# Attention-weighted graph message passing with windowed segment sums and node update

A Trainium2 kernel in raw Bass, and a series of changes to it. Each change is traced through the code, then its result is given.

The kernel normalises the node rows, builds the row tables `p_tab` and `q_tab` in DRAM, streams the edges in groups of 20 tiles of 128, and then updates the nodes in blocks. For each quarter of a group, as the code calls a run of four tiles, the tensor engine multiplies a one-hot window plus edge features by `q_win` into one of banks 0 to 4, the vector engine adds the gathered rows, and the scalar engine applies Silu. A running maximum feeds the softmax weights in `ps_w`, and one-hot matmuls into `ps_part` give the sums that the vector engine adds to `acc`. A flag computed from `bad` and `bad1` selects a general path when some edge's destination lies outside its group's window or a group's window starts before that of the group ahead of it. Each engine runs its own program in one block, and semaphores with cumulative counts order the engines.

## The inputs

The reference program's inputs, by name, type and shape:

~~~text
x: float32 [6250, 64]
src: int32 [206250]
dst: int32 [206250]
edge_attr_32: float32 [206250, 32]
L0_gnn_W1: float32 [160, 64]
L0_gnn_b1: float32 [64]
L0_gnn_W2: float32 [64, 64]
L0_gnn_b2: float32 [64]
L0_gnn_Wa1: float32 [160, 64]
L0_gnn_ba1: float32 [64]
L0_gnn_Wa2: float32 [64, 1]
L0_gnn_ba2: float32 [1]
L0_gnn_Wu1: float32 [128, 64]
L0_gnn_bu1: float32 [64]
L0_gnn_Wu2: float32 [64, 64]
L0_gnn_bu2: float32 [64]
~~~

## The kernel

This version passes the check below. Parts that the changes do not touch are left out, as marked.

~~~python
import concourse.bass as bass
from concourse import mybir
from contextlib import ExitStack
N_EDGES = 206250
EDGE_TILES = 20
F32 = mybir.dt.float32
I32 = mybir.dt.int32
ALU = mybir.AluOpType
ACT = mybir.ActivationFunctionType
AX = mybir.AxisListType
def build(nc, x, src, dst, dst_row, efT, W1, b1, W2, b2, Wa1, ba1, Wa2, ba2, Wu1, bu1, Wu2, bu2, out):
    N, D = x.shape
    DE, C = efT.shape
    U = W2.shape[0]
    E = N_EDGES
    P = 128
    H2 = 2 * U
    U1 = U + 1
    TG = EDGE_TILES
    GE = TG * P
    NG = -(-C // GE)
    LAST = NG - 1
    TQ = 4
    NQ = TG // TQ
    TL = (C - LAST * GE) // P
    DUP = C - E
    WIN = P - DE
    NT = -(-N // P)
    NP = NT * P
    LT = N - (NT - 1) * P
    NBT = 4
    NB = NT // NBT
    NPAIR = (NT + 1) // 2
    UT = 8
    UB = NT // UT
    RING = 6
    ACT_ODD = 6
# ... lines 38 to 40 left out
    PIECES = [(0, 4 * NBT), (4 * NBT, 8 * NBT), (8 * NBT, NT)]
    EPS = 1e-5
    LOW = -3.0e38
    p_tab = nc.dram_tensor("p_tab", (N, H2), F32).ap()
    q_tab = nc.dram_tensor("q_tab", (N, H2), F32).ap()
    ctx = ExitStack()
    with ctx:
        def sb(name, shape, dt=F32):
            return ctx.enter_context(nc.sbuf_tensor(name, shape, dt))
        def sem(name):
            return ctx.enter_context(nc.semaphore(name))
        def flat(t):
            return t[:].rearrange("p a b -> p (a b)")
# ... lines 54 to 122 left out
        hot_g = s2[:, 1].rearrange("p t u -> p (t u)")[:, 0:TG * P].rearrange("p (t n) -> p t n", t=TG)
        bank = [ctx.enter_context(nc.psum_tensor(f"bank{i}", [P, 512], F32)) for i in range(8)]
        ps_z = bank[0:NQ]
        ps_small = bank[5]
        ps_part = bank[6]
        ps_w = ps_small[:, 2 * P:2 * P + TG]
        iota_c = bank[7][:, 0:P]
        wa2c = bank[7][:, P:P + U]
        bu2c = bank[7][:, 2 * P:2 * P + D]
        ps_hT = bank[0:2]
        ps_p = [[bank[2], bank[3]], [bank[4], bank[6]]]
        ps_ww = bank[5]
        ps_u = [bank[3], bank[4], bank[0], bank[1], bank[2]]
        ps_zall = bank[0][:, 0:1]
        ps_y = [bank[6], bank[7]]
        (zeroed, blank, ident_ok, const_ok, w_ld, w_ld2, first_ld, x_ok, low_ok, dve_step) = (
            sem(n) for n in ("zeroed", "blank", "ident_ok", "const_ok", "w_ld", "w_ld2", "first_ld", "x_ok", "low_ok", "dve_step"))
        xc_ok, sq_ok, std_ok, ww_done, ww_ok, scale_ok = (
            sem(n) for n in ("xc_ok", "sq_ok", "std_ok", "ww_done", "ww_ok", "scale_ok"))
        x_ld = [sem(f"x_ld{h}") for h in range(len(PIECES))]
        (base_ok, baseB_done, baseB_ok, var_ok, hn_ok, hT_done, h_ok, p_done, p_act, p_dve, q_done, q_ok) = (
            sem(n) for n in ("base_ok", "baseB_done", "baseB_ok", "var_ok", "hn_ok", "hT_done", "h_ok",
                             "p_done", "p_act", "p_dve", "q_done", "q_ok"))
        row_st = [sem(f"row_st{i}") for i in range(RING)]
        ef_ld = [sem("ef_ld0"), sem("ef_ld1")]
        src_ld = [sem("src_ld0"), sem("src_ld1")]
        dst_ld, dst_b_ld = sem("dst_ld"), sem("dst_b_ld")
        win_ld = [sem("win_ld0"), sem("win_ld1")]
        gath = [[sem(f"gath{a}{q}") for q in range(NQ)] for a in range(2)]
        (row_ok, rel_ok, hot_ok, abs_ok, comb_ok) = (sem(n) for n in ("row_ok", "rel_ok", "hot_ok", "abs_ok", "comb_ok"))
        (z_done, z_ok, silu_ok, s_ok, lg_ok, qmax_ok, qmaxB_ok, top_ok, negm_ok) = (
            sem(n) for n in ("z_done", "z_ok", "silu_ok", "s_ok", "lg_ok", "qmax_ok", "qmaxB_ok", "top_ok", "negm_ok"))
        (w_ok, wm_ok, v_ok, part_done, acc_ok, ref_ok) = (
            sem(n) for n in ("w_ok", "wm_ok", "v_ok", "part_done", "acc_ok", "ref_ok"))
        (bad_ok, misfit_ok, flag_ok) = (sem(n) for n in ("bad_ok", "misfit_ok", "flag_ok"))
        (ws_ok, zp_ok, refx_ok, scaled_ok, zall_done, zall_ok, rz_ok) = (
            sem(n) for n in ("ws_ok", "zp_ok", "refx_ok", "scaled_ok", "zall_done", "zall_ok", "rz_ok"))
        (u_done, su_ok, y_done, y_ok) = (
            sem(n) for n in ("u_done", "su_ok", "y_done", "y_ok"))
        out_st = [sem("out_st0"), sem("out_st1")]
        (g_start, g_ld, g_gath, g_z, g_zok, g_th, g_pmax, g_maxT, g_gmax, g_maxB, g_negm, g_w, g_v, g_hot, g_part,
         g_acc, g_step) = (
            sem("g_" + n) for n in ("start", "ld", "gath", "z", "zok", "th", "pmax", "maxT", "gmax", "maxB", "negm",
                                    "w", "v", "hot", "part", "acc", "step"))
        turn = sem("turn")
        g_acc0, g_dve, g_silu, g_rel = sem("g_acc0"), sem("g_dve"), sem("g_silu"), sem("g_rel")
        g_zp, g_zall, g_zsum, g_rz, g_scale = (sem("g_" + n) for n in ("zp", "zall", "zsum", "rz", "scale"))
        def wait(eng, s, n):
            if not (isinstance(n, int) and n <= 0):
                eng.wait_ge(s, n)
        def groups(eng, body):
            for g in range(NG):
                body(g, g % 2)
        def tiles_of(b):
            return NBT if b < NB else 1
        def units(b):
            return UT if b < UB else 1
        def rows_of(b):
            return P if b < UB else U
        def by_act(b):
            return 2 * max(0, min(b + 1, ACT_ODD)) + max(0, b + 1 - ACT_ODD)
        def by_dve(b):
            return max(0, min(b + 1, NB) - ACT_ODD)
        def written_before(i):
            return 16 * (i // RING)
        def rows_stored(eng, fills):
            for k in range(RING):
                eng.wait_ge(row_st[k], 16 * len(range(k, fills, RING)))
        def is_last(g):
            return isinstance(g, int) and g == LAST
        def following(g):
            return tuple(g + k if not isinstance(g, int) or g + k <= LAST else None for k in (1, 2))
        def tiles(g):
            return TL if is_last(g) else TG
        def per(a, g, n):
            return (g - a) * (n // 2) + n
        def halves(t):
            return t.rearrange("p (t h u) -> p t h u", t=TQ, h=2)
        def silu_rows(a, q):
            return s2[:, a, q * TQ:(q + 1) * TQ, :].rearrange("p t (h u) -> p t h u", h=2)[:, :, :, 0:U]
        def load_window(eng, g, a):
            node = eng.value_load(base_i[0:1, bass.ds(g, 1)], min_val=0, max_val=N - WIN)
            eng.dma_start(q_win[0:WIN, a, :], q_tab[bass.ds(node, WIN), :]).then_inc(win_ld[a], 16)
        def load_ef(eng, g, a, s):
            T = tiles(g)
            eng.dma_start(comb[WIN:P, a, 0:T * P], efT[:, bass.ds(g * GE, T * P)]).then_inc(s, 16)
        def load_dst_b(eng, g):
            T = tiles(g)
            eng.dma_start(dst_b[:, 0:T * P], dst_row[:, bass.ds(g * GE, T * P)].broadcast_to([WIN, T * P])).then_inc(dst_b_ld, 16)
        x_t = x[0:(NT - 1) * P, :].rearrange("(t p) d -> p t d", p=P)
        p_t = p_tab[0:(NT - 1) * P, :].rearrange("(t p) d -> p t d", p=P)
        q_t = q_tab[0:(NT - 1) * P, :].rearrange("(t p) d -> p t d", p=P)
        out_t = out[0:(NT - 1) * P, :].rearrange("(t p) d -> p t d", p=P)
        WS = 16 * (2 * 2 + 4 + 2 + 3 + 1 + 4)
        block = ctx.enter_context(nc.Block())
        @block.sync
        def _(sp):
# ... lines 220 to 224 left out
            with nc.allow_non_contiguous_dma(reason="one dst of each group"):
                sp.dma_start(first_i[:, 0:LAST], dst_row[:, 0:LAST * GE].rearrange("a (g e) -> a g e", e=GE)[:, :, 0]).then_inc(first_ld, 16)
            sp.dma_start(first_i[:, LAST:NG], dst_row[:, LAST * GE:LAST * GE + 1]).then_inc(first_ld, 16)
            sp.dma_start(src_all[:, 0:TG], src[:, 0:TG]).then_inc(src_ld[0], 16)
            sp.dma_start(src_all[:, TG:C // P], src[:, TG:C // P]).then_inc(src_ld[1], 16)
            sp.dma_start(dst_i, dst).then_inc(dst_ld, 16)
            load_dst_b(sp, 0)
            for a in range(2):
                sp.dma_start(q_win[WIN:P, a, 0:U], W1[2 * D:2 * D + DE, :]).then_inc(w_ld2, 16)
                sp.dma_start(q_win[WIN:P, a, U:H2], Wa1[2 * D:2 * D + DE, :]).then_inc(w_ld2, 16)
            sp.dma_start(wa2[:], Wa2.rearrange("a b -> b a").broadcast_to([P, U])).then_inc(w_ld2, 16)
            sp.dma_start(ba2c[:], ba2[None, :].broadcast_to([P, 1])).then_inc(w_ld2, 16)
# ... lines 237 to 250 left out
            def store_rows(tab, tab_t, b, i):
                if b < NB:
                    sp.dma_start(tab_t[:, b * NBT:(b + 1) * NBT, :], rows[:, i % RING, :, :]).then_inc(row_st[i % RING], 16)
                else:
                    sp.dma_start(tab[(NT - 1) * P:N, :], rows[0:LT, i % RING, 0, :]).then_inc(row_st[i % RING], 16)
# ... lines 256 to 271 left out
            def load_group(g, a):
                nxt2 = following(g)[1]
                if nxt2 is not None:
                    sp.wait_ge(abs_ok, 2 * g + 4)
                    load_dst_b(sp, nxt2)
                    sp.wait_ge(z_done, (g + 1) * NQ)
                    load_ef(sp, nxt2, a, ef_ld[a])
                    load_window(sp, nxt2, a)
# ... lines 280 to 306 left out
            def gather(g, a):
                if g < 2:
                    pool.wait_ge(src_ld[g], 16)
                for q in range(tiles(g) // TQ):
                    if not (isinstance(g, int) and g < 2):
                        pool.wait_ge(z_ok, (g - 2) * NQ + q + 1)
                    for t in range(q * TQ, (q + 1) * TQ):
                        pool.indirect_dma_start(p_rows[:, a, t * H2:(t + 1) * H2], None, p_tab,
                                                bass.IndirectOffsetOnAxis(src_all[:, g * TG + t:g * TG + t + 1], 0)).then_inc(gath[a][q], 16)
# ... lines 316 to 338 left out
        def _(act):
# ... lines 340 to 349 left out
            def square(h):
                ts = slice(*PIECES[h])
                act.wait_ge(xc_ok, h + 1)
                nc.scalar.activation(sq[:, ts, :], xc[:, ts, :], ACT.Square).then_inc(sq_ok, 1)
            def root(count, t0, t1):
                act.wait_ge(var_ok, count)
                nc.scalar.activation(stat[:, 3, t0:t1], stat[:, 0, t0:t1], ACT.Sqrt).then_inc(std_ok, 1)
            def node_rows(b):
                act.wait_ge(hT_done, b + 1)
                n = (tiles_of(b) + 1) // 2 * P
                nc.scalar.activation(hP[:, 2 * b * P:2 * b * P + n], ps_hT[b % 2][:, 0:n], ACT.Relu).then_inc(h_ok, 1)
            def take_p(b):
                act.wait_ge(p_done, b + 1)
                wait(act, row_st[b % RING], written_before(b))
                for j in range(min(2 if b < ACT_ODD else 1, tiles_of(b))):
                    n = (tiles_of(b) + 1) // 2
                    nc.scalar.activation(rows[:, b % RING, j:tiles_of(b):2, :], ps_p[b % 2][j][:, 0:n * H2].rearrange("p (k u) -> p k u", u=H2),
                                         ACT.Copy).then_inc(p_act, 1)
# ... lines 368 to 379 left out
            HALF = [(0, 2 * TQ * P), (2 * TQ * P, TG * P)]
            def one_hot_abs(g, a, k):
                c0, c1 = HALF[k][0], min(HALF[k][1], tiles(g) * P)
                if k == 0:
                    act.wait_ge(dst_b_ld, 16 * (g + 1))
                    wait(act, z_done, (g - 1) * NQ)
                nc.scalar.activation(comb[0:WIN, a, c0:c1], dst_b[:, c0:c1], ACT.Abs, bias=row_of[0:WIN, bass.ds(g, 1)]).then_inc(abs_ok, 1)
            def one_hot_relu(g, a, k):
                c0, c1 = HALF[k][0], min(HALF[k][1], tiles(g) * P)
                act.wait_ge(abs_ok, 2 * g + k + 1)
                nc.scalar.activation(comb[0:WIN, a, c0:c1], comb[0:WIN, a, c0:c1], ACT.Relu, scale=-1.0, bias=ones[0:WIN, 0:1]).then_inc(comb_ok, 1)
# ... lines 391 to 405 left out
            def group(g, a):
                nxt2 = following(g)[1]
                if is_last(g):
                    weights(g - 1, 1 - a)
                for q in range(tiles(g) // TQ):
                    act.wait_ge(z_ok, g * NQ + q + 1)
                    nc.scalar.activation(silu_rows(a, q), halves(ps_z[q][:]), ACT.Silu).then_inc(silu_ok, 1)
                    if q == 2:
                        if g > 0 and not is_last(g):
                            weights(g - 1, 1 - a)
                        if nxt2 is not None:
                            one_hot_abs(nxt2, a, 0)
                    if q == 3 and nxt2 is not None:
                        one_hot_relu(nxt2, a, 0)
                    if q == 4 and nxt2 is not None:
                        one_hot_abs(nxt2, a, 1)
                        one_hot_relu(nxt2, a, 1)
# ... lines 423 to 426 left out
            for b in range(UB + 1):
                c = slice(b * UT * P, (b * UT + units(b)) * P)
                nc.scalar.activation(ref[:, c], ref[:, c], ACT.Exp, bias=last_neg[0:U1, :]).then_inc(refx_ok, 1)
            act.wait_ge(flag_ok, 1)
            misfit = act.value_load(flag[0:1, 0:1], min_val=0, max_val=1)
            with act.If(misfit == 1):
                def group_any(g):
                    for q in range(tiles(g) // TQ):
                        act.wait_ge(g_zok, g * NQ + q + 1)
                        nc.scalar.activation(silu_rows(0, q), halves(ps_z[q % 2][:]), ACT.Silu).then_inc(g_th, 1)
                    act.wait_ge(g_negm, g + 1)
                    nc.scalar.activation(ps_w[:, 0:tiles(g)], lgb[:, 0:tiles(g)], ACT.Exp, bias=neg_max[:, 1:2]).then_inc(g_w, 1)
                    nc.scalar.activation(fade[:, 0:1], neg_max[:, 0:1], ACT.Exp, scale=-1.0, bias=neg_max[:, 1:2]).then_inc(g_w, 1)
                group_any(0)
                with act.Fori(1, LAST) as g:
                    group_any(g)
                group_any(LAST)
            for b in range(UB + 1):
                n = (units(b) + 1) // 2 * P
                act.wait_ge(u_done, b + 1)
                wait(act, y_done, b - 1)
                nc.scalar.activation(su[0:rows_of(b), b % 2, 0:n], ps_u[b % 5][0:rows_of(b), 0:n], ACT.Silu, bias=bu1c[0:rows_of(b), :]).then_inc(su_ok, 1)
        @block.tensor
        def _(pe):
            pe.wait_ge(ident_ok, 1)
            pe.wait_ge(w_ld, 128)
            def transpose_rows(b):
                pe.wait_ge(hn_ok, min(b // NBT, 2) + 1)
                wait(pe, h_ok, b - 1)
                for k in range((tiles_of(b) + 1) // 2):
                    pair = xc[:, 4 * b + 2 * k:4 * b + 2 * k + 2, :].rearrange("p t d -> p (t d)")
                    last = nc.tensor.transpose(ps_hT[b % 2][:, k * P:(k + 1) * P], pair, ident[:])
                last.then_inc(hT_done, 1)
            def table_rows(b, w, done):
                for t in range(tiles_of(b)):
                    k, half = t // 2, slice(t % 2 * D, (t % 2 + 1) * D)
                    last = nc.tensor.matmul(ps_p[b % 2][t % 2][:, k * H2:(k + 1) * H2], hP[half, (2 * b + k) * P:(2 * b + k + 1) * P], w[half, :],
                                            start=True, stop=True)
                last.then_inc(done, 1)
            transpose_rows(0)
            for b in range(NB + 1):
# ... lines 468 to 473 left out
                if b == 9:
                    pe.wait_ge(base_ok, 1)
                    nc.tensor.matmul(ps_small[:, 0:NG], ones[0:1, :], base_f[:], start=True, stop=True).then_inc(baseB_done, 1)
            for b in range(NB + 1):
                if b == 0:
# ... lines 479 to 483 left out
            pe.wait_ge(baseB_ok, 1)
            nc.tensor.transpose(ps_ww[0:U, 0:U1], w2e[:], ident[0:U1, 0:U1]).then_inc(ww_done, 1)
            pe.wait_ge(ww_ok, 1)
            nc.tensor.matmul(ps_ww[0:U1, 0:U], w2T[:], wu1a[:], start=True, stop=True).then_inc(ww_done, 1)
            pe.wait_ge(ww_ok, 2)
            pe.wait_ge(q_ok, NB + 1)
            def zmm(g, a, q):
                if q == 0:
                    pe.wait_ge(ef_ld[a], per(a, g, 16))
                    pe.wait_ge(win_ld[a], per(a, g, 16))
                wait(pe, silu_ok, (g - 1) * NQ + q + 1)
                if q in (0, 2):
                    pe.wait_ge(comb_ok, 2 * g + 1 + q // 2)
                for t in range(q * TQ, (q + 1) * TQ):
                    last = nc.tensor.matmul(ps_z[q][:, (t % TQ) * H2:(t % TQ + 1) * H2], comb[:, a, t * P:(t + 1) * P], q_win[:, a, :],
                                            start=True, stop=True)
                last.then_inc(z_done, 1)
            def sums(g):
                pe.wait_ge(v_ok, g + 1)
                pe.wait_ge(hot_ok, 2 * g + 2)
                wait(pe, acc_ok, g)
                T = tiles(g)
                if g == 1:
                    pe.wait_ge(bad_ok, 1)
                    nc.tensor.transpose(ps_part[0:1, P:2 * P], bad[:, 2:3], ident[:])
                for t in range(T):
                    last = nc.tensor.matmul(ps_part[0:U1, 0:WIN], v[:, t, :], hot[:, t * WIN:(t + 1) * WIN], start=(t == 0), stop=(t == T - 1))
                last.then_inc(part_done, 1)
            def group(g, a):
                nxt = following(g)[0]
                late = not (isinstance(g, int) and g == 0)
                quarters = range(tiles(nxt) // TQ) if nxt is not None else []
                for q in [q for q in (0,) if q in quarters]:
                    zmm(nxt, 1 - a, q)
                for q in [q for q in (1, 2) if q in quarters]:
                    zmm(nxt, 1 - a, q)
                if late:
                    sums(g - 1)
                for q in [q for q in (3, 4) if q in quarters]:
                    zmm(nxt, 1 - a, q)
            def own_part(b):
                n = (units(b) + 1) // 2 * P
                wait(pe, su_ok, b - 4)
                nc.tensor.matmul(ps_u[b % 5][0:rows_of(b), 0:n], wu1d[:, 0:rows_of(b)], hP[:, b * UT // 2 * P:b * UT // 2 * P + n], start=True, stop=False)
            for q in range(NQ):
                zmm(0, 0, q)
            groups(pe, group)
# ... lines 531 to 533 left out
            pe.wait_ge(zp_ok, 1)
            pe.wait_ge(silu_ok, LAST * NQ + TL // TQ)
            nc.tensor.matmul(ps_zall, ones[:], zp[:], start=True, stop=True).then_inc(zall_done, 1)
            sums(LAST)
            pe.wait_ge(flag_ok, 1)
            misfit = pe.value_load(flag[0:1, 0:1], min_val=0, max_val=1)
            with pe.If(misfit == 1):
                def group_any(g):
                    pe.wait_ge(g_ld, (g + 1) * 48)
                    T = tiles(g)
# ... lines 544 to 550 left out
                    pe.wait_ge(g_pmax, g + 1)
                    nc.tensor.transpose(ps_small[0:1, 0:P], pmax[:], ident[:]).then_inc(g_maxT, 1)
                    pe.wait_ge(g_gmax, g + 1)
                    nc.tensor.matmul(ps_small[:, 0:1], ones[0:1, :], gmax[:], start=True, stop=True).then_inc(g_maxB, 1)
                    pe.wait_ge(g_v, g + 1)
                    def tile_sums(i):
                        pe.wait_ge(g_hot, i + 1)
                        for t in range(T):
                            last = nc.tensor.matmul(ps_part[0:U1, 0:P], v[:, t, :], hot_g[:, t, :], start=(t == 0), stop=(t == T - 1))
                        last.then_inc(g_part, 1)
# ... lines 561 to 567 left out
                pe.wait_ge(g_zp, 1)
                nc.tensor.matmul(ps_zall, ones[:], zp[:], start=True, stop=True).then_inc(g_zall, 1)
                pe.wait_ge(g_scale, 1)
            pe.wait_ge(scale_ok, 1)
            def aggregate(b):
                n = (units(b) + 1) // 2
                pe.wait_ge(scaled_ok, b + 1)
                for j in range(min(2, units(b))):
                    cols = acc[:, b * UT * P:(b * UT + units(b)) * P].rearrange("p (t n) -> p t n", n=P)[:, j::2, :]
                    last = nc.tensor.matmul(ps_u[b % 5][j * U:(j + 1) * U, 0:n * P].rearrange("p (t n) -> p t n", n=P), wws[:], cols,
                                            start=False, stop=True)
                last.then_inc(u_done, 1)
            def new_rows(b):
                pe.wait_ge(su_ok, b + 1)
                wait(pe, y_ok, b - 1)
                for k in range((units(b) + 1) // 2):
                    n = D * min(2, units(b) - 2 * k)
                    last = nc.tensor.matmul(ps_y[b % 2][:, k * P:k * P + n], su[0:n, b % 2, k * P:(k + 1) * P], wu2d[0:n, 0:n], start=True, stop=True)
                last.then_inc(y_done, 1)
            own_part(2)
            for b in range(UB + 1):
                aggregate(b)
                if 3 + b <= UB:
                    own_part(3 + b)
                if b > 0:
                    new_rows(b - 1)
            new_rows(UB)
        @block.vector
        def _(dve):
            steps = [0]
            def chain(ins):
                steps[0] += 1
                ins.then_inc(dve_step, 1)
                dve.wait_ge(dve_step, steps[0])
            var, std, inv, t1, t2, scale = (stat[:, i, :] for i in (0, 3, 4, 1, 2, 5))
            def centre(h):
                ts, big = slice(*PIECES[h]), [P, PIECES[h][1] - PIECES[h][0], D]
                dve.wait_ge(x_ld[h], 32 if h == 2 else 16)
                chain(nc.vector.tensor_reduce(stat[:, 0, ts], x_sb[:, ts, :], AX.X, ALU.add))
                chain(nc.vector.tensor_scalar(stat[:, 1, ts], stat[:, 0, ts], 1.0 / D, None, ALU.mult))
                nc.vector.tensor_tensor(xc[:, ts, :], x_sb[:, ts, :], stat[:, 1, ts].unsqueeze(2).broadcast_to(big), ALU.subtract).then_inc(xc_ok, 1)
            def variance(h):
                ts = slice(*PIECES[h])
                dve.wait_ge(sq_ok, h + 1)
                chain(nc.vector.tensor_reduce(stat[:, 2, ts], sq[:, ts, :], AX.X, ALU.add))
                nc.vector.tensor_scalar(var[:, ts], stat[:, 2, ts], 1.0 / D, EPS, ALU.mult, ALU.add).then_inc(var_ok, 1)
            def inverse_root(count, a, b):
                ts = slice(a, b)
                dve.wait_ge(std_ok, count)
                chain(nc.vector.reciprocal(inv[:, ts], std[:, ts]))
                chain(nc.vector.tensor_tensor(t1[:, ts], var[:, ts], inv[:, ts], ALU.mult))
                chain(nc.vector.tensor_tensor(t2[:, ts], t1[:, ts], inv[:, ts], ALU.mult))
                chain(nc.vector.tensor_scalar(t1[:, ts], t2[:, ts], -0.5, 1.5, ALU.mult, ALU.add))
                chain(nc.vector.tensor_tensor(scale[:, ts], inv[:, ts], t1[:, ts], ALU.mult))
            def normalise(h):
                ts, big = slice(*PIECES[h]), [P, PIECES[h][1] - PIECES[h][0], D]
                nc.vector.tensor_tensor(xc[:, ts, :], xc[:, ts, :], scale[:, ts].unsqueeze(2).broadcast_to(big), ALU.mult).then_inc(hn_ok, 1)
            def take_p(b):
                dve.wait_ge(p_done, b + 1)
                wait(dve, row_st[b % RING], written_before(b))
                nc.vector.tensor_copy(rows[:, b % RING, 1::2, :], ps_p[b % 2][1][:, 0:2 * H2].rearrange("p (k u) -> p k u", u=H2)).then_inc(p_dve, 1)
# ... lines 629 to 650 left out
            chain(nc.vector.tensor_scalar(base_f[:], first_f[:], float(N - WIN), None, ALU.min))
            nc.vector.tensor_copy(base_i[:], base_f[:]).then_inc(base_ok, 1)
            for b in range(ACT_ODD, NB):
                take_p(b)
            dve.wait_ge(baseB_done, 1)
            dve.wait_ge(const_ok, 4)
            nc.vector.tensor_scalar(row_of[:], ps_small[:, 0:NG], -1.0, row_no[:], ALU.mult, ALU.add).then_inc(row_ok, 1)
            nc.vector.tensor_copy(base[:], ps_small[:, 0:NG]).then_inc(baseB_ok, 1)
            dve.wait_ge(w_ld2, WS)
            for b in range(NB + 1):
# ... lines 661 to 663 left out
            CG = LAST * TG
            nc.vector.tensor_tensor(rel[:, 0:CG].rearrange("p (g t) -> p g t", t=TG), dst_i[:, 0:CG].rearrange("p (g t) -> p g t", t=TG),
                                    base[:, 0:LAST].unsqueeze(2).broadcast_to([P, LAST, TG]), ALU.subtract).then_inc(rel_ok, 1)
            nc.vector.tensor_scalar(rel[:, CG:CG + TL], dst_i[:, CG:CG + TL], base[:, LAST:NG], None, ALU.subtract).then_inc(rel_ok, 1)
            dve.wait_ge(ww_done, 1)
            nc.vector.tensor_copy(w2T[:], ps_ww[0:U, 0:U1]).then_inc(ww_ok, 1)
            chain(nc.vector.tensor_copy(wa2c, wa2[:]))
            chain(nc.vector.tensor_copy(bu2c, bu2b[:]))
            chain(nc.vector.tensor_copy(iota_c, iota[:]))
            dve.wait_ge(ww_done, 2)
            nc.vector.tensor_copy(ww[:], ps_ww[0:U1, 0:U]).then_inc(ww_ok, 1)
            nc.vector.memset(zp[:], 0.0)
            rows_stored(dve, 2 * (NB + 1))
            chain(nc.vector.memset(s2[:, :, :, U:U1], 1.0))
            def worst_fit():
                dve.wait_ge(rel_ok, 2)
                chain(nc.vector.tensor_tensor(back[:, 0:LAST], base_f[:, 0:LAST], base_f[:, 1:NG], ALU.subtract))
                chain(nc.vector.tensor_reduce(bad1[:, 0:1], back[:, 0:LAST], AX.X, ALU.max))
                chain(nc.vector.tensor_reduce(bad[:, 0:1], rel[:], AX.X, ALU.max))
                chain(nc.vector.tensor_reduce(bad[:, 1:2], rel[:], AX.X, ALU.min))
                chain(nc.vector.tensor_scalar(bad[:, 0:1], bad[:, 0:1], float(1 - WIN), None, ALU.add))
                nc.vector.scalar_tensor_tensor(bad[:, 2:3], bad[:, 1:2], -1.0, bad[:, 0:1], ALU.mult, ALU.max).then_inc(bad_ok, 1)
            def set_flag():
                dve.wait_ge(misfit_ok, 1)
                chain(nc.vector.tensor_tensor(bad1[:, 2:3], bad1[:, 1:2], bad1[:, 0:1], ALU.max))
                nc.vector.tensor_scalar(flag[:], bad1[:, 2:3], 0.0, None, ALU.is_gt).then_inc(flag_ok, 1)
            def one_hots(g, k):
                T = tiles(g)
                t0, n = k * (T // 2), T // 2
                nc.vector.tensor_tensor(hot[:, t0 * WIN:(t0 + n) * WIN].rearrange("p (t n) -> p t n", t=n),
                                        iota_c[:, 0:WIN].unsqueeze(1).broadcast_to([P, n, WIN]),
                                        rel[:, bass.ds(g * TG + t0, n)].unsqueeze(2).broadcast_to([P, n, WIN]), ALU.is_equal).then_inc(hot_ok, 1)
            def set_ref(g, node):
                nc.vector.tensor_scalar(ref[:, bass.ds(node, WIN)], ones[0:U1, 0:WIN], neg_max[0:U1, bass.ds(g, 1)], -1.0, ALU.mult, ALU.mult).then_inc(ref_ok, 1)
            def add_part(g, a):
                node = dve.value_load(base_i[0:1, bass.ds(g, 1)], min_val=0, max_val=N - WIN)
                dve.wait_ge(part_done, g + 1)
                if g == 1:
                    nc.vector.tensor_reduce(bad1[:, 1:2], ps_part[0:1, P:2 * P], AX.X, ALU.max).then_inc(misfit_ok, 1)
                    set_flag()
                win = acc[:, bass.ds(node, WIN)]
                nc.vector.scalar_tensor_tensor(win, win, fade[0:U1, a:a + 1], ps_part[0:U1, 0:WIN], ALU.mult, ALU.add).then_inc(acc_ok, 1)
                set_ref(g, node)
                nc.vector.scalar_tensor_tensor(zp[:], zp[:], fade[:, a:a + 1], wsum[:, a:a + 1], ALU.mult, ALU.add).then_inc(ref_ok, 1)
            def logits(a, q0, q1, silu_sem, silu_count, s_sem, base_count):
                t0, t1 = q0 * TQ, q1 * TQ
                att = s2[:, a, t0:t1, U1:U1 + U]
                dve.wait_ge(silu_sem, silu_count)
                wait(dve, s_sem, base_count)
                nc.vector.tensor_tensor(prod[:, 0:t1 - t0], att, wa2c.unsqueeze(1).broadcast_to([P, t1 - t0, U]), ALU.mult).then_inc(s_sem, 1)
                dve.wait_ge(s_sem, base_count + 1)
                nc.vector.tensor_reduce(lg[:, t0:t1], prod[:, 0:t1 - t0], AX.X, ALU.add).then_inc(s_sem, 1)
            def weigh(T, a, ab):
                nc.vector.tensor_reduce(wsum[:, a:a + 1], ps_w[:, 0:T], AX.X, ALU.add)
                return nc.vector.tensor_tensor(v[:, 0:T, :], s2[:, ab, 0:T, 0:U1], ps_w[:, 0:T].unsqueeze(2).broadcast_to([P, T, U1]), ALU.mult)
            def add_rows(g, a, q):
                dve.wait_ge(z_done, g * NQ + q + 1)
                dve.wait_ge(gath[a][q], per(a, g, 16 * TQ))
                nc.vector.tensor_tensor(ps_z[q][:], ps_z[q][:], p_rows[:, a, q * 512:(q + 1) * 512], ALU.add).then_inc(z_ok, 1)
            def biased(g):
                T = tiles(g)
                dve.wait_ge(s_ok, (g + 1) * 4 if g < LAST else g * 4 + T // TQ * 2)
                nc.vector.tensor_scalar(lgb[:, 0:T], lg[:, 0:T], ba2c[:], None, ALU.add).then_inc(lg_ok, 1)
                for k in range(1, 4):
                    lanes = slice(32 * k, 32 * (k + 1))
                    nc.vector.tensor_scalar(lgb[0:32, k * T:(k + 1) * T], lg[lanes, 0:T], ba2c[lanes, :], None, ALU.add).then_inc(lg_ok, 1)
            def lane_max(g):
                T = tiles(g)
                dve.wait_ge(lg_ok, 4 * (g + 1))
                nc.vector.tensor_reduce(qmax[:], lgb[0:32, 0:4 * T], AX.X, ALU.max).then_inc(qmax_ok, 1)
            def spread_max(g):
                dve.wait_ge(qmax_ok, g + 1)
                nc.vector.transpose(qmaxB[:], qmax[:].broadcast_to([32, 32])).then_inc(qmaxB_ok, 1)
                dve.wait_ge(qmaxB_ok, g + 1)
                nc.vector.tensor_reduce(top[:], qmaxB[:], AX.X, ALU.max).then_inc(top_ok, 1)
            def running_max(g):
                dve.wait_ge(top_ok, g + 1)
                wait(dve, negm_ok, 4 * g)
                for k in range(4):
                    nm = neg_max[32 * k:32 * (k + 1), bass.ds(g, 1)]
                    if g == 0:
                        nc.vector.tensor_scalar(nm, top[:], -1.0, None, ALU.mult).then_inc(negm_ok, 1)
                    else:
                        nc.vector.scalar_tensor_tensor(nm, top[:], -1.0, neg_max[0:32, bass.ds(g - 1, 1)], ALU.mult, ALU.min).then_inc(negm_ok, 1)
            def weighted(g, a):
                T = tiles(g)
                dve.wait_ge(w_ok, 2 * g + 2)
                weigh(T, a, a).then_inc(v_ok, 1)
            def group(g, a):
                nxt = g + 1
                late = g > 0
                add_rows(g, a, 1)
                if late:
                    spread_max(g - 1)
                add_rows(g, a, 2)
                logits(a, 0, 2, silu_ok, g * NQ + 2, s_ok, g * 4)
                if late:
                    running_max(g - 1)
                if g > 1:
                    add_part(g - 2, a)
                if late:
                    one_hots(g - 1, 0)
                add_rows(g, a, 3)
                if late:
                    one_hots(g - 1, 1)
                    weighted(g - 1, 1 - a)
                add_rows(g, a, 4)
                logits(a, 2, NQ, silu_ok, g * NQ + NQ, s_ok, g * 4 + 2)
                biased(g)
                add_rows(nxt, 1 - a, 0)
                lane_max(g)
            def last_group(g, a):
                Q = TL // TQ
                spread_max(g - 1)
                running_max(g - 1)
                add_part(g - 2, a)
                one_hots(g - 1, 0)
                one_hots(g - 1, 1)
                weighted(g - 1, 1 - a)
                for q in range(Q):
# ... lines 784 to 792 left out
            def total_weight(zall_done, zall_ok, rz_ok, scale_ok):
                dve.wait_ge(zall_done, 1)
                nc.vector.tensor_copy(zall[:], ps_zall).then_inc(zall_ok, 1)
                dve.wait_ge(zall_ok, 1)
                nc.vector.reciprocal(rz[:], zall[:]).then_inc(rz_ok, 1)
                dve.wait_ge(rz_ok, 1)
                nc.vector.tensor_scalar(wws[:], ww[:], rz[0:U1, :], None, ALU.mult).then_inc(scale_ok, 1)
            add_rows(0, 0, 0)
            for g in range(LAST):
# ... lines 802 to 804 left out
                if g == 2:
                    nc.vector.tensor_tensor(x_sb[:], x_sb[:], bu2c.unsqueeze(1).broadcast_to([P, NT, D]), ALU.add).then_inc(x_ok, 1)
            last_group(LAST, 0)
            node = dve.value_load(base_i[0:1, LAST:NG], min_val=0, max_val=N - WIN)
            spread_max(LAST)
            running_max(LAST)
            dve.wait_ge(negm_ok, 4 * NG)
            set_ref(LAST, node)
            nc.vector.tensor_copy(last_neg[:], neg_max[:, LAST:NG]).then_inc(low_ok, 1)
            dve.wait_ge(w_ok, 2 * NG)
            nc.vector.tensor_tensor(ps_w[:, 0:TL], ps_w[:, 0:TL], mask[:], ALU.mult).then_inc(wm_ok, 1)
            dve.wait_ge(wm_ok, 1)
            nc.vector.tensor_reduce(wsum[:, 0:1], ps_w[:, 0:TL], AX.X, ALU.add).then_inc(ws_ok, 1)
            dve.wait_ge(ws_ok, 1)
            nc.vector.scalar_tensor_tensor(zp[:], zp[:], fade[:, 0:1], wsum[:, 0:1], ALU.mult, ALU.add).then_inc(zp_ok, 1)
            nc.vector.tensor_tensor(v[:, 0:TL, :], s2[:, 0, 0:TL, 0:U1], ps_w[:, 0:TL].unsqueeze(2).broadcast_to([P, TL, U1]), ALU.mult).then_inc(v_ok, 1)
            total_weight(zall_done, zall_ok, rz_ok, scale_ok)
            dve.wait_ge(part_done, NG)
            win = acc[:, bass.ds(node, WIN)]
            nc.vector.scalar_tensor_tensor(win, win, fade[0:U1, 0:1], ps_part[0:U1, 0:WIN], ALU.mult, ALU.add).then_inc(acc_ok, 1)
            dve.wait_ge(acc_ok, NG)
            misfit = dve.value_load(flag[0:1, 0:1], min_val=0, max_val=1)
            with dve.If(misfit == 1):
                nc.vector.memset(acc[:], 0.0).then_inc(g_acc0, 1)
                nc.vector.memset(neg_max[:, 0:1], -LOW).then_inc(g_acc0, 1)
                nc.vector.memset(zp[:], 0.0).then_inc(g_acc0, 1)
                dve.wait_ge(g_acc0, 3)
                dve.wait_ge(g_step, 1)
                def group_any(g):
                    nc.vector.memset(bad[:, 0:1], 0.0).then_inc(g_start, 1)
                    k = [0]
                    per_group = NQ + 6
                    T = tiles(g)
                    def link(ins):
                        k[0] += 1
                        ins.then_inc(g_dve, 1)
                        dve.wait_ge(g_dve, g * per_group + k[0])
                    dve.wait_ge(g_gath, g * 32 * TG + 32 * T)
                    for q in range(T // TQ):
                        dve.wait_ge(g_z, g * NQ + q + 1)
                        link(nc.vector.tensor_tensor(ps_z[q % 2][:], ps_z[q % 2][:], p_rows[:, 0, q * 512:(q + 1) * 512], ALU.add))
                        nc.vector.tensor_tensor(ps_z[q % 2][:], ps_z[q % 2][:], p_rows[:, 1, q * 512:(q + 1) * 512], ALU.add).then_inc(g_zok, 1)
                        logits(0, q, q + 1, g_th, g * NQ + q + 1, g_silu, (g * NQ + q) * 2)
                    dve.wait_ge(g_silu, (g * NQ + T // TQ) * 2)
                    link(nc.vector.tensor_scalar(lgb[:, 0:T], lg[:, 0:T], ba2c[:], None, ALU.add))
                    nc.vector.tensor_reduce(pmax[:], lgb[:, 0:T], AX.X, ALU.max).then_inc(g_pmax, 1)
                    dve.wait_ge(g_maxT, g + 1)
                    nc.vector.tensor_reduce(gmax[:], ps_small[0:1, 0:P], AX.X, ALU.max).then_inc(g_gmax, 1)
                    dve.wait_ge(g_maxB, g + 1)
                    nc.vector.scalar_tensor_tensor(neg_max[:, 1:2], ps_small[:, 0:1], -1.0, neg_max[:, 0:1], ALU.mult, ALU.min).then_inc(g_negm, 1)
                    dve.wait_ge(g_w, 2 * g + 2)
                    link(nc.vector.tensor_copy(neg_max[:, 0:1], neg_max[:, 1:2]))
# ... lines 857 to 866 left out
                    def tile_sums(i, count):
                        nc.vector.tensor_scalar(rel_g[:, 1, 0:T], rel_g[:, 0, 0:T], tile0[:, bass.ds(i, 1)], None, ALU.subtract).then_inc(g_rel, 1)
                        dve.wait_ge(g_rel, count + 1)
                        nc.vector.tensor_tensor(hot_g[:, 0:T, :], iota_c.unsqueeze(1).broadcast_to([P, T, P]),
                                                rel_g[:, 1, 0:T].unsqueeze(2).broadcast_to([P, T, P]), ALU.is_equal).then_inc(g_hot, 1)
                        dve.wait_ge(g_part, count + 1)
                        cols = acc[:, bass.ds(i * P, P)]
                        nc.vector.tensor_tensor(cols, cols, ps_part[0:U1, 0:P], ALU.add).then_inc(g_acc, 1)
                        dve.wait_ge(g_acc, count + 1)
                    dve.sem_inc(turn, 1)
                    with dve.Fori(0, NT) as i:
                        tile_sums(i, g * NT + i)
                group_any(0)
                with dve.Fori(1, LAST) as g:
                    group_any(g)
                group_any(LAST)
                dve.sem_inc(g_zp, 1)
                total_weight(g_zall, g_zsum, g_rz, g_scale)
                dve.wait_ge(refx_ok, UB + 1)
                nc.vector.memset(ref[:], 1.0).then_inc(g_acc0, 1)
                dve.wait_ge(g_acc0, 4)
            def rescale(b):
                c = slice(b * UT * P, (b * UT + units(b)) * P)
                dve.wait_ge(refx_ok, b + 1)
                nc.vector.tensor_tensor(acc[:, c], acc[:, c], ref[:, c], ALU.mult).then_inc(scaled_ok, 1)
            def whole_y(b):
                n = units(b)
                dve.wait_ge(y_done, b + 1)
                wait(dve, out_st[b % 2], 8 * (b - b % 2))
                nc.vector.tensor_tensor(y[:, b % 2, 0:n, :], ps_y[b % 2][:, 0:n * D].rearrange("p (t d) -> p t d", t=n),
                                        x_sb[:, b * UT:b * UT + n, :], ALU.add).then_inc(y_ok, 1)
            dve.wait_ge(x_ok, 1)
            rescale(0)
# ... lines 900 to 904 left out
_INS = ["x"] + ["L0_gnn_" + n for n in ("W1", "b1", "W2", "b2", "Wa1", "ba1", "Wa2", "ba2", "Wu1", "bu1", "Wu2", "bu2")]
def kernel(**inputs):
# ... lines 907 to 909 left out
    P = 128
    GE = EDGE_TILES * P
# ... lines 912 to 925 left out
    for name in ["x", "src", "dst", "dst_row", "efT"] + _INS[1:]:
        a = np.ascontiguousarray(laid[name])
        arrays[name] = a
        args.append(nc.dram_tensor(name, a.shape, mybir.dt.from_np(a.dtype), kind="ExternalInput").ap())
    args.append(nc.dram_tensor("out", inputs["x"].shape, F32, kind="ExternalOutput").ap())
# ... lines 931 to 934 left out
~~~

## The check

Each version is built for the chip and then run in the instruction-level simulator with its race detector on. The run must end, and the outputs must be finite and agree with the reference within bounds. A version can fail by a data race (a PSUM bank conflict among them), a semaphore race, a deadlock, NaN or inf, wrong values, a read of memory that it has not written, or a refusal by the build. The simulator fills memory that was never written with NaN and refuses most reads of bytes that still belong to an earlier tile.

## Change 1, to the kernel above

This one passes the check and is taken as given; some later changes start from it.

~~~diff
--- before.py
+++ after.py
@@ -154,7 +154,7 @@
             sem(n) for n in ("z_done", "z_ok", "silu_ok", "s_ok", "lg_ok", "qmax_ok", "qmaxB_ok", "top_ok", "negm_ok"))
         (w_ok, wm_ok, v_ok, part_done, acc_ok, ref_ok) = (
             sem(n) for n in ("w_ok", "wm_ok", "v_ok", "part_done", "acc_ok", "ref_ok"))
-        (bad_ok, misfit_ok, flag_ok) = (sem(n) for n in ("bad_ok", "misfit_ok", "flag_ok"))
+        (bad_ok, badT_done, misfit_ok, flag_ok) = (sem(n) for n in ("bad_ok", "badT_done", "misfit_ok", "flag_ok"))
         (ws_ok, zp_ok, refx_ok, scaled_ok, zall_done, zall_ok, rz_ok) = (
             sem(n) for n in ("ws_ok", "zp_ok", "refx_ok", "scaled_ok", "zall_done", "zall_ok", "rz_ok"))
         (u_done, su_ok, y_done, y_ok) = (
~~~

## Change 2, on top of change 1

~~~diff
--- before.py
+++ after.py
@@ -503,18 +503,20 @@
                 pe.wait_ge(hot_ok, 2 * g + 2)
                 wait(pe, acc_ok, g)
                 T = tiles(g)
-                if g == 1:
-                    pe.wait_ge(bad_ok, 1)
-                    nc.tensor.transpose(ps_part[0:1, P:2 * P], bad[:, 2:3], ident[:])
                 for t in range(T):
                     last = nc.tensor.matmul(ps_part[0:U1, 0:WIN], v[:, t, :], hot[:, t * WIN:(t + 1) * WIN], start=(t == 0), stop=(t == T - 1))
                 last.then_inc(part_done, 1)
+            def turn_bad():
+                pe.wait_ge(bad_ok, 1)
+                nc.tensor.transpose(ps_small[0:1, P:2 * P], bad[:, 2:3], ident[:]).then_inc(badT_done, 1)
             def group(g, a):
                 nxt = following(g)[0]
                 late = not (isinstance(g, int) and g == 0)
                 quarters = range(tiles(nxt) // TQ) if nxt is not None else []
                 for q in [q for q in (0,) if q in quarters]:
                     zmm(nxt, 1 - a, q)
+                if g == 2:
+                    turn_bad()
                 for q in [q for q in (1, 2) if q in quarters]:
                     zmm(nxt, 1 - a, q)
                 if late:
@@ -698,9 +700,6 @@
             def add_part(g, a):
                 node = dve.value_load(base_i[0:1, bass.ds(g, 1)], min_val=0, max_val=N - WIN)
                 dve.wait_ge(part_done, g + 1)
-                if g == 1:
-                    nc.vector.tensor_reduce(bad1[:, 1:2], ps_part[0:1, P:2 * P], AX.X, ALU.max).then_inc(misfit_ok, 1)
-                    set_flag()
                 win = acc[:, bass.ds(node, WIN)]
                 nc.vector.scalar_tensor_tensor(win, win, fade[0:U1, a:a + 1], ps_part[0:U1, 0:WIN], ALU.mult, ALU.add).then_inc(acc_ok, 1)
                 set_ref(g, node)
@@ -745,6 +744,10 @@
                         nc.vector.tensor_scalar(nm, top[:], -1.0, None, ALU.mult).then_inc(negm_ok, 1)
                     else:
                         nc.vector.scalar_tensor_tensor(nm, top[:], -1.0, neg_max[0:32, bass.ds(g - 1, 1)], ALU.mult, ALU.min).then_inc(negm_ok, 1)
+            def misfit_max():
+                dve.wait_ge(badT_done, 1)
+                nc.vector.tensor_reduce(bad1[:, 1:2], ps_small[0:1, P:2 * P], AX.X, ALU.max).then_inc(misfit_ok, 1)
+                set_flag()
             def weighted(g, a):
                 T = tiles(g)
                 dve.wait_ge(w_ok, 2 * g + 2)
@@ -768,6 +771,8 @@
                     one_hots(g - 1, 1)
                     weighted(g - 1, 1 - a)
                 add_rows(g, a, 4)
+                if g == 2:
+                    misfit_max()
                 logits(a, 2, NQ, silu_ok, g * NQ + NQ, s_ok, g * 4 + 2)
                 biased(g)
                 add_rows(nxt, 1 - a, 0)
~~~

The change moves the transpose of `bad` from `sums` to `turn_bad`, writing `ps_small`, and its reduction from `add_part` to `misfit_max`, both called in group 2. Two things are to be checked: whether the transpose and reduction in `ps_small` stay clear of the accesses to `ps_w` in that bank, and whether `bad_ok` and `badT_done` are each raised without needing work queued behind their waits.

`ps_small` is `bank[5]`. `ps_w` is its columns 256 to 275 on 128 partitions, and the transpose writes columns 128 to 255 of partition 0. The bytes differ, but the Trainium skill (PSUM — Partial Sum Buffer) keeps engines apart by bank and 32-partition quadrant, and both write in the quadrant of partitions 0 to 31.

The scalar engine calls `weights(1, 1)` in group 2 after the third Silu. That Silu's `z_ok` 13 reaches back to `z_done` 13, a tensor-engine product of group 1. `turn_bad` follows `zmm(3, 1, 0)`, which waits for its loads, `silu_ok` 11 and `comb_ok` 7; the scalar engine raises both counts before `weights(1, 1)`, so it does not wait for the weights. The transpose raises only `badT_done`. Its one wait, in `misfit_max`, stands behind `weighted(1, 1)` and that call's `w_ok` 4, and the scalar program is unchanged.

`bad_ok` comes from `worst_fit` and was already awaited in this tensor-engine group. `badT_done` needs `silu_ok` 11 and `comb_ok` 7, neither of which needs `misfit_max`. The fault is the bank: the write of `ps_w` and the transpose are unordered, and can collide on the chip as well.

Verdict: it fails with a data race.

Result: the version failed with a data race.

~~~text
PsumBankConflict: PSUM bank conflict (core 0): Activation WRITE(bank5) and the earlier PE WRITE(bank5) both use PSUM bank 5, partitions 0-31, and nothing orders them: the earlier instruction is PE instruction #211 and engine Activation is only synchronized with PE instructions through #178. Two engines may not access one 2048-byte PSUM bank within the same 32-partition quadrant at the same time, reads included and whether or not their bytes overlap (here partitions 0-0 on PE and 0-127 on Activation): the bank is one single-ported RAM per partition and the hardware does not arbitrate. On trn2 the NEFF runs to completion and NRT reports TRAINIUM_NC_ERROR_TYPE_PSUM_COLLISION (NRT_EXEC_COMPLETED_WITH_ERR, code 1004), a colliding read can return corrupted data and a colliding Activation or DVE write is mostly dropped; measured for every pairing of a PE write, an Activation read or write and a DVE read or write in one block, clean across quadrants and across banks. Order the two with a semaphore wait, or put them on different banks. (neuron-cc's scheduler fences such pairs, in a pass concourse does not run; Tile serializes the accesses to each PSUM bank.)
[cut]
~~~

## Change 3, to the kernel above

~~~diff
--- before.py
+++ after.py
@@ -814,15 +814,12 @@
             dve.wait_ge(w_ok, 2 * NG)
             nc.vector.tensor_tensor(ps_w[:, 0:TL], ps_w[:, 0:TL], mask[:], ALU.mult).then_inc(wm_ok, 1)
             dve.wait_ge(wm_ok, 1)
+            nc.vector.tensor_tensor(v[:, 0:TL, :], s2[:, 0, 0:TL, 0:U1], ps_w[:, 0:TL].unsqueeze(2).broadcast_to([P, TL, U1]), ALU.mult).then_inc(v_ok, 1)
+            one_hots(LAST, 1)
             nc.vector.tensor_reduce(wsum[:, 0:1], ps_w[:, 0:TL], AX.X, ALU.add).then_inc(ws_ok, 1)
             dve.wait_ge(ws_ok, 1)
             nc.vector.scalar_tensor_tensor(zp[:], zp[:], fade[:, 0:1], wsum[:, 0:1], ALU.mult, ALU.add).then_inc(zp_ok, 1)
-            nc.vector.tensor_tensor(v[:, 0:TL, :], s2[:, 0, 0:TL, 0:U1], ps_w[:, 0:TL].unsqueeze(2).broadcast_to([P, TL, U1]), ALU.mult).then_inc(v_ok, 1)
             total_weight(zall_done, zall_ok, rz_ok, scale_ok)
-            dve.wait_ge(part_done, NG)
-            win = acc[:, bass.ds(node, WIN)]
-            nc.vector.scalar_tensor_tensor(win, win, fade[0:U1, 0:1], ps_part[0:U1, 0:WIN], ALU.mult, ALU.add).then_inc(acc_ok, 1)
-            dve.wait_ge(acc_ok, NG)
             misfit = dve.value_load(flag[0:1, 0:1], min_val=0, max_val=1)
             with dve.If(misfit == 1):
                 nc.vector.memset(acc[:], 0.0).then_inc(g_acc0, 1)
@@ -884,7 +881,13 @@
                 total_weight(g_zall, g_zsum, g_rz, g_scale)
                 dve.wait_ge(refx_ok, UB + 1)
                 nc.vector.memset(ref[:], 1.0).then_inc(g_acc0, 1)
-                dve.wait_ge(g_acc0, 4)
+                nc.vector.memset(fade[:, 0:1], 1.0).then_inc(g_acc0, 1)
+                nc.vector.memset(ps_part[0:U1, 0:WIN], 0.0).then_inc(g_acc0, 1)
+                dve.wait_ge(g_acc0, 6)
+            dve.wait_ge(part_done, NG)
+            win = acc[:, bass.ds(node, WIN)]
+            nc.vector.scalar_tensor_tensor(win, win, fade[0:U1, 0:1], ps_part[0:U1, 0:WIN], ALU.mult, ALU.add).then_inc(acc_ok, 1)
+            dve.wait_ge(acc_ok, NG)
             def rescale(b):
                 c = slice(b * UT * P, (b * UT + units(b)) * P)
                 dve.wait_ge(refx_ok, b + 1)
~~~

The change computes the last `v` earlier, adds a `one_hots(LAST, 1)` call, and moves the last `acc` update behind the misfit branch, which now also sets `fade` and `ps_part`. Two things are to be checked: whether the added write of `hot` is ordered before `sums(LAST)` reads it, and whether the late update leaves `acc` right whether or not the branch runs.

`one_hots(LAST, 1)` writes the second half of the last group's `hot`. Before `sums(LAST)` reads it, the tensor engine passes `pe.wait_ge(zp_ok, 1)`. On the vector engine, whose queue is in order, the `wsum` reduction and the wait on its `ws_ok` lie between that write and `zp_ok`. An early `hot_ok` is thus harmless. The previous reader is finished too. `sums(LAST)` needs `acc_ok` at `LAST`, so `add_part(LAST - 1)` and its `part_done` wait are issued, and no `add_part` follows `last_group`.

With the branch skipped, the update still waits for `part_done` at `NG` and uses the same `fade` and `ps_part`. `rescale(0)` follows its `acc_ok`. `new_rows(0)`, which reuses bank 6, needs `su_ok` 1, hence `u_done` 1, hence `scaled_ok` 1, so it comes later.

With the branch taken, `acc` is rebuilt, `fade` becomes 1.0 and `ps_part` 0.0. `g_acc0` counts 3 + 1 + 2 = 6, and the update computes `acc` times 1 plus 0.

Verdict: it passes the check.

Result: the version passed the check.

## Change 4, to the kernel above

~~~diff
--- before.py
+++ after.py
@@ -132,8 +132,8 @@
         ps_hT = bank[0:2]
         ps_p = [[bank[2], bank[3]], [bank[4], bank[6]]]
         ps_ww = bank[5]
-        ps_u = [bank[3], bank[4], bank[0], bank[1], bank[2]]
-        ps_zall = bank[0][:, 0:1]
+        ps_u = [bank[3], bank[4], bank[0], bank[1], bank[2], bank[5], bank[3]]
+        ps_zall = bank[7][:, 2 * P + D:2 * P + D + 1]
         ps_y = [bank[6], bank[7]]
         (zeroed, blank, ident_ok, const_ok, w_ld, w_ld2, first_ld, x_ok, low_ok, dve_step) = (
             sem(n) for n in ("zeroed", "blank", "ident_ok", "const_ok", "w_ld", "w_ld2", "first_ld", "x_ok", "low_ok", "dve_step"))
@@ -150,6 +150,7 @@
         win_ld = [sem("win_ld0"), sem("win_ld1")]
         gath = [[sem(f"gath{a}{q}") for q in range(NQ)] for a in range(2)]
         (row_ok, rel_ok, hot_ok, abs_ok, comb_ok) = (sem(n) for n in ("row_ok", "rel_ok", "hot_ok", "abs_ok", "comb_ok"))
+        tile_ok = sem("tile_ok")
         (z_done, z_ok, silu_ok, s_ok, lg_ok, qmax_ok, qmaxB_ok, top_ok, negm_ok) = (
             sem(n) for n in ("z_done", "z_ok", "silu_ok", "s_ok", "lg_ok", "qmax_ok", "qmaxB_ok", "top_ok", "negm_ok"))
         (w_ok, wm_ok, v_ok, part_done, acc_ok, ref_ok) = (
~~~

The change lengthens `ps_u` to seven entries, moves `ps_zall` from `bank[0]` to a column of `bank[7]`, and declares a semaphore `tile_ok`. Two things are to be checked: whether the `ps_zall` column is disjoint from `iota_c`, `wa2c` and `bu2c` and is read before `ps_y` reuses `bank[7]`, and whether `own_part`, `aggregate` and the `Silu` read still index the same `ps_u` bank for each block.

A quarter's four tiles of `H2` columns fill 512, so `U` is 64; `whole_y` reads densely what `new_rows` writes at steps of `P` per pair, so `D` is 64. In `bank[7]`, `iota_c` holds columns 0 to 127, `wa2c` 128 to 191, `bu2c` 256 to 319, and `ps_zall` is column 320. Its matmul has `start=True`, which clears status bits and not data (the Trainium skill, PSUM — Partial Sum Buffer), so the tables survive.

The matmul waits for `zp_ok` 1. The vector engine's bank 7 reads precede its `ws_ok` wait; after `zp_ok` it reads `ps_w` in bank 5 and then waits for `zall_done`. In the branch, `g_zp` follows the last `g_acc` wait. `scale_ok` and `g_scale` follow the reads of `ps_zall`, and the tensor engine awaits them before `new_rows(1)` writes bank 7.

`own_part`, `aggregate` and the Silu all index `ps_u[b % 5]`. Entries 0 to 4 are unchanged, and that index never selects entry 5 or 6. The diff gives `tile_ok` no wait and no increment.

Verdict: it passes the check.

Result: the version passed the check.

## Change 5, on top of change 1

~~~diff
--- before.py
+++ after.py
@@ -503,9 +503,6 @@
                 pe.wait_ge(hot_ok, 2 * g + 2)
                 wait(pe, acc_ok, g)
                 T = tiles(g)
-                if g == 1:
-                    pe.wait_ge(bad_ok, 1)
-                    nc.tensor.transpose(ps_part[0:1, P:2 * P], bad[:, 2:3], ident[:])
                 for t in range(T):
                     last = nc.tensor.matmul(ps_part[0:U1, 0:WIN], v[:, t, :], hot[:, t * WIN:(t + 1) * WIN], start=(t == 0), stop=(t == T - 1))
                 last.then_inc(part_done, 1)
@@ -698,9 +695,6 @@
             def add_part(g, a):
                 node = dve.value_load(base_i[0:1, bass.ds(g, 1)], min_val=0, max_val=N - WIN)
                 dve.wait_ge(part_done, g + 1)
-                if g == 1:
-                    nc.vector.tensor_reduce(bad1[:, 1:2], ps_part[0:1, P:2 * P], AX.X, ALU.max).then_inc(misfit_ok, 1)
-                    set_flag()
                 win = acc[:, bass.ds(node, WIN)]
                 nc.vector.scalar_tensor_tensor(win, win, fade[0:U1, a:a + 1], ps_part[0:U1, 0:WIN], ALU.mult, ALU.add).then_inc(acc_ok, 1)
                 set_ref(g, node)
@@ -745,6 +739,10 @@
                         nc.vector.tensor_scalar(nm, top[:], -1.0, None, ALU.mult).then_inc(negm_ok, 1)
                     else:
                         nc.vector.scalar_tensor_tensor(nm, top[:], -1.0, neg_max[0:32, bass.ds(g - 1, 1)], ALU.mult, ALU.min).then_inc(negm_ok, 1)
+            def misfit_max():
+                dve.wait_ge(badT_done, 1)
+                nc.vector.tensor_reduce(bad1[:, 1:2], ps_small[0:1, P:2 * P], AX.X, ALU.max).then_inc(misfit_ok, 1)
+                set_flag()
             def weighted(g, a):
                 T = tiles(g)
                 dve.wait_ge(w_ok, 2 * g + 2)
~~~

The change removes the transpose of `bad` from `sums` and the reduction with `set_flag` from `add_part`, and defines `misfit_max`, which waits on `badT_done` and reduces from `ps_small`. Two things are to be checked: whether `flag_ok` still reaches 1 for the waits on the scalar and tensor engines, and whether `flag` is written before the vector engine's `value_load` reads it.

`flag_ok` is raised by the last instruction of `set_flag`. The diff takes its call out of `add_part` and places it in `misfit_max`, but adds no call of `misfit_max`. That name is new, so no unchanged line can call it. `flag_ok` therefore stays 0, while the scalar and tensor engines each wait for 1 before their `value_load`.

The vector engine has no wait on `flag_ok`. It passes `dve.wait_ge(acc_ok, NG)` and then runs `dve.value_load(flag[0:1, 0:1], min_val=0, max_val=1)`. Until now `add_part(1, ...)` ran `set_flag` long before. The write `nc.vector.tensor_scalar(flag[:], ...)` is no longer issued, so the load reads memory that the kernel never wrote.

The vector engine does get there. `part_done` reaches `NG` through `sums(LAST)`, and `zall_done` reaches 1; both are issued ahead of `pe.wait_ge(flag_ok, 1)`. The stopped scalar and tensor engines are a second fault, a deadlock. It shows only once nothing moves, and the vector engine reaches the unwritten `flag` while it is still running.

Verdict: it reads memory that it has not written, or goes out of bounds.

Result: the version read memory that it had not written, or went out of bounds.

~~~text
RuntimeError: Attempt to read data for sbuf tensor flag (id: 41) accessed memory that's uninitialized
~~~
